# A change to a kernel

A Trainium2 kernel in Tile. Each change is traced through the code before it is run; then its result is given, and at the end why.

## The inputs

From the reference program:

~~~python
kernel_name = 'mk_adj_preln_d2_adj_512_650f68'
~~~

The reference program's inputs, by name, type and shape:

~~~text
x: float32 [2708, 512]
adj: float32 [2708, 2708]
L0_gnn_W: float32 [8, 512, 64]
L0_gnn_b: float32 [8, 64]
L0_gnn_a_self: float32 [8, 64]
L0_gnn_a_neigh: float32 [8, 64]
L1_gnn_W1: float32 [512, 64]
L1_gnn_W2: float32 [64, 64]
L1_gnn_W3: float32 [512, 64]
L1_gnn_U1: float32 [2, 512, 512]
L1_gnn_U2: float32 [2, 512, 512]
L1_gnn_U3: float32 [2, 512, 512]
L1_gnn_gamma: float32 [512]
L1_gnn_beta: float32 [512]
~~~

## The kernel

This version passes the check below. Parts that the changes do not touch are left out, as marked.

~~~python
import math
from contextlib import ExitStack
import concourse.bass as bass
import concourse.tile as tile
from concourse import mybir
from concourse.masks import make_identity
from concourse._compat import with_exitstack
F32 = mybir.dt.float32
BF16 = mybir.dt.bfloat16
I32 = mybir.dt.int32
U8 = mybir.dt.uint8
F32R = mybir.dt.float32r
AF = mybir.ActivationFunctionType
OP = mybir.AluOpType
AX = mybir.AxisListType
PSUM = bass.MemoryType.PSUM
DRAM = bass.MemoryType.DRAM
PE = mybir.EngineType.PE
ACT = mybir.EngineType.Activation
DVE = mybir.EngineType.DVE
SP = mybir.EngineType.SP
P = 128
LEAKY_ALPHA = 0.2
LN_EPS = 1e-5
P_NUC = 0.9
X_LO = math.exp(-4.0)
X_HI = 1.003
BISECT_STEPS = 28
GUESS = ((0.715, -0.82, 0.4), (0.711, -0.798, 0.392))
ABOUT = ((0.88, 1.0, 1.12), (0.84, 0.93, 1.0, 1.07, 1.16))
LOOKS = ((0, 0), (0, 1))
CURVE = 0.4
CAP = 0.06
AIM = (4.0, 8.0)
ROUNDS = ((2, 2), (4, 3))
MORE_ROUNDS = 3
NEXT = (8, 16)
TINY = 2.0 ** -80
ROUND = 1.5 * 2.0 ** 23
# ... lines 40 to 59 left out
):
    nc = tc.nc
    N, D = x.shape
    H, _, DH = w_gat.shape
    DA = w1.shape[1]
    STEPS = u1.shape[0]
    assert D == H * DH == 512 and STEPS == 2 and DA == 64
    KD = D // P
    NT = -(-N // P)
    rows = [min(P, N - i * P) for i in range(NT)]
    cols = [slice(i * P, i * P + rows[i]) for i in range(NT)]
    NFULL = N // P
    NCH = -(-N // 512)
    CW = -(-(-(-N // NCH)) // 4) * 4
    chunks = [(c, min(c + CW, N)) for c in range(0, N, CW)]
    TG = 4
    tgroups = [list(range(g, min(g + TG, NT))) for g in range(0, NT, TG)]
    G = 2
    pairs = [list(range(g, min(g + G, NT))) for g in range(0, NT, G)]
    quads = [list(range(g, min(g + 2 * G, NT))) for g in range(0, NT, 2 * G)]
    dram = ctx.enter_context(tc.tile_pool(name="dram", bufs=1, space=DRAM))
    const = ctx.enter_context(tc.tile_pool(name="const", bufs=1))
    xb_d = dram.tile([N, D], F32, name="xb_d")
    va_d = dram.tile([N, D], F32, name="va_d")
    y_d = dram.tile([N, D], F32, name="y_d")
    kq_d = [dram.tile([P, 2, NT * P], F32, name=f"kq_d{s}") for s in range(STEPS)]
    s_d = dram.tile([NT * P, NT * P], F32, name="s_d")
    vhl_d = dram.tile([NT * P, 2, D], F32, name="vhl_d")
    fhl_d = dram.tile([NT * P, 2, D], F32, name="fhl_d")
    bhl_d = dram.tile([NT * P, 2, D], F32, name="bhl_d")
    tt_d = [dram.tile([P, KD, 2 * G * P], F32, name=f"tt_d{i}") for i in range(len(quads))]
    xa_d = dram.tile([N, D], F32, name="xa_d")
    en_d = dram.tile([H, N], F32, name="en_d")
    rank_d = dram.tile([NT * P], BF16, name="rank_d")
    ident = const.tile([P, P], F32, name="ident")
    make_identity(nc, ident)
    nhalf = const.tile([P, 1], F32, name="nhalf")
    nc.vector.memset(nhalf, -0.5)
    rsum = const.tile([P, NT], F32, name="rsum")
    csum = const.tile([P, NT], F32, name="csum")
    rinv = const.tile([P, NT], F32, name="rinv")
    cinv = const.tile([P, NT], F32, name="cinv")
    ratio = const.tile([P, NT], F32, name="ratio")
    def row_bcast(ap, n):
        return bass.AP(tensor=ap.tensor, offset=ap.offset, ap=[[0, P], [1, n]])
    def moments(pool, src, pr):
        st = pool.tile([P, 6], F32, name="ln_st")
        mv = pool.tile([P, 2], F32, name="ln_mv")
        rs = pool.tile([P, 1], F32, name="ln_rs")
        nc.vector.bn_stats(st[:pr], src)
        nc.vector.bn_aggr(mv[:pr], st[:pr])
        nc.gpsimd.tensor_scalar(rs[:pr], mv[:pr, 1:2], LN_EPS, None, op0=OP.add)
        nc.gpsimd.tensor_tensor(rs[:pr], rs[:pr], nhalf[:pr], OP.pow)
        return mv[:pr, 0:1], rs[:pr]
    def transposed(pool, psum, src, pr, name):
        pt = psum.tile([P, KD, P], F32, name="t")
        for k in range(KD):
            nc.tensor.transpose(pt[:, k, :pr], src[:pr, k * P:(k + 1) * P], ident[:pr, :pr])
        dst = pool.tile([P, KD, P], F32, name=name)
        nc.scalar.copy(dst[:, :, :pr], pt[:, :, :pr])
        return dst
    kw = const.tile([P, KD, 2 * DA], F32, name="kw")
    def project(pool, pk, v_t, t, s, bufs=None):
        pr = rows[t]
        for k in range(KD):
            nc.tensor.matmul(pk[:, :pr], lhsT=kw[:, k, :], rhs=v_t[:, k, :pr], start=(k == 0), stop=(k == KD - 1))
        big = pool.tile([P, P], F32, name="kq_b", bufs=bufs)
        hl = pool.tile([P, 2, P], F32, name="kq_hl", bufs=bufs)
# ... lines 128 to 136 left out
    def split_rows(pool, eng, x, t, to):
        pr = rows[t]
        hl = pool.tile([P, 2, D], F32, name="split_hl")
        if pr < P:
            nc.gpsimd.memset(hl, 0.0)
        nc.vector.tensor_scalar(hl[:pr, 0].bitcast(I32), x.bitcast(I32), -4096, None, op0=OP.bitwise_and)
        eng.tensor_tensor(hl[:pr, 1], x, hl[:pr, 0], op=OP.subtract)
        nc.gpsimd.dma_start(out=to[t * P:(t + 1) * P], in_=hl)
    C = 1.0 - LEAKY_ALPHA
    DV = DH + 1
    HG = 4
    hgroups = [list(range(g, min(g + HG, H))) for g in range(0, H, HG)]
    NB = -(-NT // TG)
# ... lines 150 to 153 left out
    with ExitStack() as l0:
        big = l0.enter_context(tc.tile_pool(name="l0", bufs=1))
        fw = big.tile([P, NT, H, DV], F32, name="fw")
        kk = big.tile([P, NT, H], F32, name="kk")
        b_b = big.tile([P, D], F32, name="b_b")
        fsum = big.tile([P, D], F32, name="fsum")
        lone = big.tile([P, NT], F32, name="lone")
        lone_n = big.tile([P, NT], F32, name="lone_n")
        cpart = big.tile([P, NT, len(tchunks)], F32, name="cpart")
        nc.sync.dma_start(out=b_b, in_=row_bcast(b_gat, D))
        beta_b = big.tile([P, D], F32, name="beta_b")
        nc.sync.dma_start(out=beta_b, in_=row_bcast(beta, D))
        with tc.tile_pool(name="l0w", bufs=1) as wp, tc.tile_pool(name="l0p", bufs=2) as pp, \
                tc.tile_pool(name="l0ps", bufs=2, space=PSUM) as ps:
            def cleared(t):
                pr = rows[t]
                xt = pp.tile([P, D], F32, name="xt", bufs=3)
                nc.sync.dma_start(out=xt[:pr], in_=x[cols[t], :])
                h = pp.tile([P, D], F32, name="h", bufs=3)
                mean, rs = moments(pp, xt[:pr], pr)
                nc.vector.tensor_scalar(h[:pr], xt[:pr], mean, rs, op0=OP.subtract, op1=OP.mult)
                nc.gpsimd.tensor_scalar(h[:pr], h[:pr], 0.0, None, op0=OP.max)
                return h
            hts = [cleared(t) for t in range(min(2, NT))]
            w_sb = wp.tile([P, KD, D], F32, name="w_sb")
# ... lines 179 to 183 left out
            wa = wp.tile([P, KD, 2 * H], F32, name="wa")
            for i, vec in enumerate((a_self, a_neigh)):
                v_b = pp.tile([P, D], F32, name="v_b")
                nc.sync.dma_start(out=v_b, in_=row_bcast(vec, D))
                for k in range(KD):
                    prod = pp.tile([P, D], F32, name="prod")
# ... lines 190 to 194 left out
            w1_sb = wp.tile([P, KD, DA], F32, name="w1_sb")
            w2_sb = wp.tile([DA, DA], F32, name="w2_sb")
            w1_t = wp.tile([DA, KD, P], F32, name="w1_t")
            nc.sync.dma_start(out=w1_sb, in_=w1.rearrange("(k p) a -> p k a", p=P))
            nc.sync.dma_start(out=w2_sb, in_=w2)
            pw_t = ps.tile([P, KD, P], F32, name="tp")[:DA]
# ... lines 201 to 203 left out
            pw = ps.tile([P, D], F32, name="pf")[:, :KD * DA].rearrange("p (k a) -> p k a", k=KD)
# ... lines 205 to 207 left out
            hs = wp.tile([P, KD, NT], F32, name="hs")
            for t in range(NT):
                pr = rows[t]
                h = hts[t]
                pt = ps.tile([P, KD, P], F32, name="tp")
                h_t = pp.tile([P, KD, P], F32, name="h_t")
# ... lines 214 to 220 left out
                pf = ps.tile([P, D], F32, name="pf")
                pe = ps.tile([P, 2 * H], F32, name="pe")
# ... lines 223 to 230 left out
                if t % TG == 0:
                    es = pp.tile([P, TG, H], F32, name="es")
# ... lines 233 to 235 left out
                if t % TG == TG - 1 or t == NT - 1:
                    pr_t = ps.tile([TG * H, P], F32, name="pr_t")
                    nc.tensor.transpose(pr_t, es.rearrange("p t h -> p (t h)"), ident)
                    r_t = pp.tile([TG * H, P], F32, name="r_t")
# ... lines 240 to 246 left out
            hsum = wp.tile([P, KD], F32, name="hsum")
            nc.vector.tensor_reduce(hsum, hs, axis=AX.X, op=OP.add)
            psum_f = ps.tile([P, D], F32, name="pf")
            for k in range(KD):
                hsum_b = pp.tile([P, P], F32, name="hsum_b")
# ... lines 252 to 255 left out
        adjp = l0.enter_context(tc.tile_pool(name="l0adj", bufs=2))
        rbp = l0.enter_context(tc.tile_pool(name="l0r", bufs=2))
        tp = l0.enter_context(tc.tile_pool(name="l0t", bufs=10))
        work = l0.enter_context(tc.tile_pool(name="l0work", bufs=2))
        small = l0.enter_context(tc.tile_pool(name="l0small", bufs=3))
        halves = l0.enter_context(tc.tile_pool(name="l0halves", bufs=1))
        ps_o = l0.enter_context(tc.tile_pool(name="l0pso", bufs=6, space=PSUM))
        ps_t = l0.enter_context(tc.tile_pool(name="l0pst", bufs=1, space=PSUM))
        def row_sums(t):
            pr = rows[t]
            arow = adjp.tile([P, N], F32, name="arow", bufs=1)
            nc.sync.dma_start(out=arow[:pr], in_=adj[cols[t], :])
            nc.scalar.activation(arow[:pr], arow[:pr], AF.Copy, accum_out=rsum[:pr, t:t + 1])
            nc.gpsimd.tensor_scalar(lone[:pr, t:t + 1], rsum[:pr, t:t + 1], 0.0, None, op0=OP.is_equal)
            nc.gpsimd.tensor_scalar(lone_n[:pr, t:t + 1], lone[:pr, t:t + 1], float(N), None, op0=OP.mult)
        def shares(grp, n0, cw):
            r_b = rbp.tile([P, HG, 512], F32, name="r_b")
            nc.sync.dma_start(
                out=r_b[:, :len(grp), :cw],
                in_=bass.AP(tensor=en_d.tensor, offset=en_d.offset + grp[0] * N + n0,
                            ap=[[0, P], [N, len(grp)], [1, cw]]))
            return r_b
        def finished(t, o_t, c0, bank, final):
# ... lines 279 to 281 left out
            def turned():
                xt = work.tile([P, D], F32, name="xt0", bufs=3)
                nc.sync.dma_start(out=xt[:pr], in_=x[cols[t], :])
                held.append(xt)
                for g, grp in enumerate(hgroups):
                    pn = bank(g)
                    pns.append(pn[:, :HG * DV].rearrange("p (h d) -> p h d", h=HG))
                    for i, hd in enumerate(grp):
                        nc.tensor.transpose(pns[g][:pr, i, :], o_t[:, hd, c0:c0 + pr], ident[:DV, :DV])
            def shared():
                den = small.tile([P, H], F32, name="den")
                rden = small.tile([P, H], F32, name="rden")
                o = work.tile([P, D], F32, name="o", bufs=3)
# ... lines 295 to 307 left out
            def normed():
                xt, o = held
                nc.vector.scalar_tensor_tensor(o[:pr], o[:pr], 0.0, xt[:pr], op0=OP.max, op1=OP.add)
                if final:
                    nc.vector.tensor_copy(xt[:pr], o[:pr])
                held.extend(moments(small, o[:pr], pr))
                if not final:
                    with_beta(o)
            def with_beta(o):
                xt = held[0]
                nc.gpsimd.tensor_add(xt[:pr], o[:pr], beta_b[:pr])
                nc.gpsimd.dma_start(out=xb_d[cols[t], :], in_=xt[:pr])
            def cleared():
                _, o, mean, rs = held
                v = work.tile([P, D], F32, name="v", bufs=3)
                held.append(v)
                nc.vector.tensor_scalar(o[:pr], o[:pr], mean, rs, op0=OP.subtract, op1=OP.mult)
                nc.scalar.activation(v[:pr], o[:pr], AF.Relu)
                nc.gpsimd.dma_start(out=va_d[cols[t], :], in_=v[:pr])
            def asked():
                v = held[4]
                pt = bank(0).rearrange("p (k d) -> p k d", k=KD)
                for k in range(KD):
                    nc.tensor.transpose(pt[:, k, :pr], v[:pr, k * P:(k + 1) * P], ident[:pr, :pr])
                v_t = work.tile([P, KD, P], F32, name="v_t", bufs=2)
                nc.scalar.copy(v_t[:, :, :pr], pt[:, :, :pr])
                if not final:
                    split_rows(halves, nc.gpsimd, v[:pr], t, vhl_d)
                project(halves, bank(1), v_t, t, 0, bufs=TG)
            def rest():
                split_rows(halves, nc.vector, held[4][:pr], t, vhl_d)
                with_beta(held[0])
            return [turned, shared, normed, cleared, asked] + [rest] * final
        later = {}
        for ci, tiles in enumerate(tchunks):
# ... lines 343 to 346 left out
            for t in range(NT):
                pr = rows[t]
                a_c.append(adjp.tile([P, 512], F32, name="a_c", bufs=NT + 2))
                nc.sync.dma_start(out=a_c[t][:pr, :cw], in_=adj_t[cols[t], n0:n1])
                s_c = small.tile([P, 512], F32R, name="s_c", bufs=4)
# ... lines 352 to 363 left out
            o_t = work.tile([DV, H, 512], F32, name="o_t", bufs=1)
            for grp, r_b in zip(hgroups, r_bs):
                po = [ps_o.tile([P, 512], F32, name="po")[:DV] for _ in grp]
                for t in range(NT):
                    pr = rows[t]
                    for i, hd in enumerate(grp):
                        e = tp.tile([P, 512], F32, name="e")
# ... lines 371 to 379 left out
            for i, t in enumerate(tiles):
                if final:
                    bank = lambda g: ps_o.tile([P, 512], F32, name="po")
                else:
                    bank = lambda g: ps_t.tile([P, 512], F32, name=f"pn{g}")
# ... lines 385 to 401 left out
    sides = const.tile([P, 2, G], F32, name="sides")
    nc.vector.memset(sides[:, 0], 0.0)
    nc.vector.memset(sides[:, 1], 1.0)
    powers = const.tile([P, STEPS, 2, G], F32, name="powers")
# ... lines 406 to 409 left out
    for s in range(STEPS):
        for k in set(LOOKS[s]):
            about[s, k] = const.tile([P, len(ABOUT[k]), G], F32, name=f"about{s}{k}")
            for j, m in enumerate(ABOUT[k]):
                nc.vector.memset(about[s, k][:, j], -(m * math.exp(GUESS[s][2])) ** 4)
    quarter = const.tile([P, max(len(a) for a in ABOUT), G], F32, name="quarter")
    nc.vector.memset(quarter, 0.25)
    weights = const.tile([P, G + 1], F32, name="weights")
    for i in range(G + 1):
        nc.vector.memset(weights[:, i:i + 1], float(1 << i))
    down = const.tile([P, 1], F32, name="down")
    below_d = const.tile([P, P], BF16, name="below_d")
    with tc.tile_pool(name="ramps", bufs=1) as pool:
        ones = pool.tile([P, P], F32, name="ones")
        across = pool.tile([P, P], F32, name="across")
# ... lines 425 to 428 left out
    MA = max(len(a) for a in ABOUT)
    class Logits:
        def __init__(self, pools, s, grp, keys, rank):
            self.pools, self.s, self.grp, self.keys, self.rank = pools, s, grp, keys, rank
            self.p = []
            self.first = grp is pairs[0]
            self.about = about[s, LOOKS[s][not self.first]]
            self.na = self.about.shape[1]
            self.quarter = quarter[:, :self.na]
        def queries(self):
            _, small, _ = self.pools
            self.q = []
            for t in self.grp:
                q = small.tile([P, 2, P], F32R, name="q_t", bufs=2 * G)
                for i in range(2):
                    nc.sync.dma_start(out=q[i * DA:(i + 1) * DA].bitcast(F32),
                                      in_=kq_d[self.s][DA:, :, t * P:(t + 1) * P])
                self.q.append(q)
        def products(self):
            wide, small, ps_l = self.pools
            for q, t in zip(self.q, self.grp):
                pr = rows[t]
                p = wide.tile([P, N], F32, name="p", bufs=4)
                for c0, c1 in chunks:
                    pl = ps_l.tile([P, 512], F32, name="t")
                    for i in range(2):
                        nc.tensor.matmul(pl[:, :c1 - c0], lhsT=q[:, i], rhs=self.keys[:, c0:c1],
                                         start=(i == 0), stop=(i == 1))
                    nc.scalar.copy(p[:pr, c0:c1], pl[:pr, :c1 - c0])
                self.p.append(p)
        def exp(self, looks=True):
            _, small, _ = self.pools
            gp = nc.gpsimd
            NA = self.na
            grp = self.grp
            self.sums = small.tile([P, 2, G], F32, name="sums")
            self.tot, self.half = self.sums[:, 0], self.sums[:, 1]
            self.pts = small.tile([P, MA, 3, G], F32, name="pts")[:, :NA]
            self.th = small.tile([P, MA, G], F32, name="th_a")[:, :NA]
            self.thr, self.top, self.cap = (small.tile([P, G], F32, name=n) for n in ("thr", "top", "cap"))
            self.nth = small.tile([P, MA, G], F32, name="nth", bufs=1)[:, :NA]
            self.above = small.tile([P, MA, G], F32, name="above", bufs=1)[:, :NA]
            self.signs = small.tile([P, MA, G], F32, name="signs", bufs=1)[:, :NA]
# ... lines 472 to 475 left out
            nmx = small.tile([P, 2, G], F32, name="nmx1")
# ... lines 477 to 479 left out
            def over(i, func, **kw):
                pr = rows[self.grp[i]]
                junk = small.tile([P, N], U8, name="junk_a", bufs=1)
                nc.scalar.activation(junk[:pr], self.p[i][:pr], func, **kw)
            def root(i, pr):
                nc.scalar.mul(nmx[:pr, 1, i:i + 1], nmx[:pr, 0, i:i + 1], 0.5)
                over(i, AF.Exp, scale=0.5, bias=nmx[:pr, 1, i:i + 1], accum_out=self.half[:pr, i:i + 1])
            def full(i, pr):
                nc.scalar.activation(self.p[i][:pr], self.p[i][:pr], AF.Exp, bias=nmx[:pr, 0, i:i + 1],
                                     accum_out=self.tot[:pr, i:i + 1])
            def points():
                x0 = small.tile([P, 2, G], F32, name="x0")
                gp.tensor_tensor(x0, self.sums, powers[:, self.s], op=OP.pow)
                gp.tensor_tensor(x0[:, 0], x0[:, 0], x0[:, 1], op=OP.mult)
                gp.tensor_tensor(self.nth, x0[:, 0].unsqueeze(1).to_broadcast([P, NA, G]), self.about, op=OP.mult)
                gp.tensor_scalar(self.nth, self.nth, -(X_LO * 1.2) ** 4, -0.9995 ** 4, op0=OP.min, op1=OP.max)
                gp.tensor_scalar(self.th, self.nth, -1.0, None, op0=OP.mult)
                gp.tensor_tensor(self.pts[:, :, 0], self.th, self.quarter, op=OP.pow)
                gp.tensor_scalar(self.thr, self.tot, P_NUC, None, op0=OP.mult)
                gp.tensor_scalar(self.top, self.tot, 1.0 + CURVE, None, op0=OP.mult)
                gp.tensor_scalar(self.cap, self.tot, CAP, None, op0=OP.mult)
            def masses():
                gp.tensor_scalar(self.signs, self.signs, 0.5, 0.5 * N, op0=OP.mult, op1=OP.add)
                gp.tensor_tensor(self.signs, self.signs, self.th, op=OP.mult)
                gp.tensor_tensor(self.pts[:, :, 2], self.signs, self.above, op=OP.add)
# ... lines 505 to 513 left out
                            def look(i=i, j=j, pr=rows[t], func=func, to=to):
                                over(i, func, bias=self.nth[:pr, j, i:i + 1], accum_out=to[:pr, j, i:i + 1])
# ... lines 516 to 518 left out
    class Opened:
        def __init__(self, lg, looked, junk):
# ... lines 521 to 524 left out
            def vec(name, *shape, dtype=F32):
                return small.tile([P, *shape, G], dtype, name=name, bufs=2)
# ... lines 527 to 536 left out
        def aim(self, dst, th):
            v, lg = nc.vector, self.lg
            v.scalar_tensor_tensor(dst, th, AIM[lg.s], lg.cap, op0=OP.mult, op1=OP.min)
            v.scalar_tensor_tensor(dst, lg.tot, 1.0 - P_NUC + CURVE, dst, op0=OP.mult, op1=OP.add)
            v.reciprocal(dst, dst)
        def mass(self, i, pr, th, dst):
            p = self.lg.p[i][:pr]
            nc.vector.scalar_tensor_tensor(self.junk_b[:pr], p, th, p, op0=OP.is_ge, op1=OP.mult, accum_out=dst)
        def ready(self):
            v, lg = nc.vector, self.lg
            if lg.ragged:
                v.memset(self.cur, 0.0)
            pg, NA = lg.pts[:, :, 1], lg.na
            v.tensor_tensor(pg, lg.top.unsqueeze(1).to_broadcast([P, NA, G]), lg.pts[:, :, 2], op=OP.subtract)
            self.aim(self.g0, lg.th[:, lg.na // 2])
# ... lines 552 to 570 left out
        def point(self, aims):
# ... lines 572 to 582 left out
            if aims:
                v.tensor_copy(fr, self.g0)
                self.aim(self.g0, th)
                v.tensor_tensor(fr, fr, self.g0, op=OP.subtract)
                v.tensor_tensor(ends[:, :, 1], ends[:, :, 1], fr.unsqueeze(1).to_broadcast([P, 2, G]), op=OP.add)
    def search(lg, o, junk, early, late, then=None):
        (wide, small, _), grp, ps_, tot, thr, s = lg.pools, lg.grp, lg.p, lg.tot, lg.thr, lg.s
        v = nc.vector
        nx = NEXT[s]
        begins = o is None
        if begins:
            o = Opened(lg, False, junk)
            for j in range(lg.na):
                for x in o.tiles:
                    o.mass(*x, lg.th[:x[1], j, x[0]:x[0] + 1], lg.pts[:x[1], j, 2, x[0]:x[0] + 1])
            o.ready()
            o.bracket()
        tiles, aim, mass = o.tiles, o.aim, o.mass
        ends, cur, th, g0, side, d, fr = o.ends, o.cur, o.th, o.g0, o.side, o.d, o.fr
        junk_b = o.junk_b
        keep = [wide.tile([P, N], F32, name="keep") for _ in tiles]
        def vec(name, *shape, dtype=F32):
            return small.tile([P, *shape, G], dtype, name=name, bufs=1)
        def rounds(n, aim_at=None):
            for it in range(n):
                if not (it == 0 and aim_at is not None and o.pointed):
                    o.point(it in (aim_at or ()))
                if begun:
                    begun.pop()()
                if it == 0 and s and aim_at is not None:
                    begun.append(early())
                for i, pr in tiles:
                    mass(i, pr, th[:pr, i:i + 1], cur[:pr, 2, i:i + 1])
                v.tensor_tensor(fr, lg.top, cur[:, 2], op=OP.subtract)
                v.reciprocal(fr, fr)
                v.tensor_tensor(cur[:, 1], fr, g0, op=OP.subtract)
                v.scalar_tensor_tensor(side, cur[:, 1].unsqueeze(1).to_broadcast([P, 2, G]), 0.0, sides,
                                       op0=OP.is_ge, op1=OP.not_equal)
                v.copy_predicated(ends, side.unsqueeze(2).to_broadcast([P, 2, 3, G]),
                                  cur.unsqueeze(1).to_broadcast([P, 2, 3, G]))
                if it == 0 and not s and aim_at is not None:
                    begun.append(early())
# ... lines 625 to 631 left out
        def choose():
            v.tensor_tensor(low, ends[:, 0, 2], thr, op=OP.is_lt)
            v.tensor_copy(kept[:, 0], ends[:, 1, 0])
            v.tensor_copy(kept[:, 1], ends[:, 1, 2])
            v.copy_predicated(kept[:, 0], low, ends[:, 0, 0])
            v.copy_predicated(kept[:, 1], low, ends[:, 0, 2])
            v.tensor_mul(th, kept[:, 0], kept[:, 0])
            v.tensor_mul(th, th, th)
        choose()
        vn = small.tile([P, G, nx], F32, name="vn", bufs=1)
        sn = small.tile([P, G, nx], F32, name="sn", bufs=1)
        left = vec("left")
        eighth = small.tile([P, G, nx // 8], F32, name="eighth", bufs=1)
        cut = vec("cut")
        den = small.tile([P, G], F32, name="den1")
# ... lines 647 to 651 left out
        flag = small.tile([P, 32], F32, name="flag", bufs=1)
        flag_t = small.tile([P, 32], F32, name="flag_t", bufs=1)
        code = small.tile([P, 1], F32, name="code", bufs=1)
        code_i = small.tile([P, 1], I32, name="code_i", bufs=1)
# ... lines 656 to 659 left out
        def kept_from(i, pr):
            v.scalar_tensor_tensor(keep[i][:pr], ps_[i][:pr], cut[:pr, i:i + 1], ps_[i][:pr],
                                   op0=OP.is_ge, op1=OP.mult, accum_out=den[:pr, i:i + 1])
        def kept_ranked(i, pr):
            v.tensor_scalar(junk_b[:pr], lg.rank[:pr], room[:pr, i:i + 1], TINY, op0=OP.is_ge, op1=OP.mult)
            v.scalar_tensor_tensor(junk_b[:pr], ps_[i][:pr], cut[:pr, i:i + 1], junk_b[:pr],
                                   op0=OP.subtract, op1=OP.is_ge)
            v.scalar_tensor_tensor(keep[i][:pr], junk_b[:pr], 1.0, ps_[i][:pr],
                                   op0=OP.mult, op1=OP.mult, accum_out=den[:pr, i:i + 1])
# ... lines 669 to 715 left out
        def finish(go):
# ... lines 717 to 728 left out
            rest = small.tile([P, G, nx], F32, name="rest", bufs=1)
# ... lines 730 to 821 left out
        rden = small.tile([P, G], F32, name="rden1")
        v.reciprocal(rden, den)
        return (keep, rden), nxt[0]
    big = ctx.enter_context(tc.tile_pool(name="big", bufs=1))
    va = big.tile([P, NT, D], F32, name="va")
    keys = big.tile([P, N], F32R, name="keys")
    for s in range(STEPS):
        last = s == STEPS - 1
        with ExitStack() as st:
            wide = st.enter_context(tc.tile_pool(name=f"s{s}wide", bufs=2, reuse_waits="tile"))
            sp = st.enter_context(tc.tile_pool(name=f"s{s}sp", bufs=4 if last else 3, reuse_waits="tile"))
            work = st.enter_context(tc.tile_pool(name=f"s{s}work", bufs=2, reuse_waits="tile"))
            up = st.enter_context(tc.tile_pool(name=f"s{s}u", bufs=2, reuse_waits="tile"))
            parts = None if last else st.enter_context(tc.tile_pool(name=f"s{s}parts", bufs=2, reuse_waits="tile"))
            small = st.enter_context(tc.tile_pool(name=f"s{s}small", bufs=2, reuse_waits="tile"))
            ps_t = st.enter_context(tc.tile_pool(name=f"s{s}pst", bufs=2, space=PSUM, reuse_waits="tile"))
            ps_a = st.enter_context(tc.tile_pool(name=f"s{s}psa", bufs=2, space=PSUM, reuse_waits="tile"))
            ps_s = st.enter_context(tc.tile_pool(name=f"s{s}pss", bufs=1, space=PSUM, reuse_waits="tile"))
# ... lines 840 to 843 left out
            if last:
                also = st.enter_context(tc.tile_pool(name="s1also", bufs=1))
            rank = also.tile([P, N], BF16, name="rank") if last else None
            def values():
                for t in range(NT):
                    nc.sync.dma_start(out=va[:rows[t], t, :], in_=(xa_d if last else va_d)[cols[t], :])
            if last:
                g_b = also.tile([P, D], F32, name="g_b")
                nc.sync.dma_start(out=g_b, in_=row_bcast(gamma, D))
            def part(half, b):
                if b // 2 >= len(quads):
                    return []
                quad = quads[b // 2]
                first = b % 2 == 0
                w = len(quad) * P
                hl_d = (fhl_d if first else bhl_d) if last else vhl_d
                steps = []
                def product(c):
                    if c == 0:
                        half[:] = [ps_s.tile([P, D], F32, name=f"q{i}") for i in range(len(quad) if last else KD)]
                    if c == NT // 4 and last and first:
                        across_t.append(work.tile([P, KD, 2 * G * P], F32, name="tt", bufs=1))
                        nc.sync.dma_start(out=across_t[-1][:, :, :w], in_=tt_d[b // 2][:, :, :w])
                    hl = sp.tile([P, 2, D], F32R, name="hl", bufs=3)
                    nc.sync.dma_start(out=hl.bitcast(F32), in_=hl_d[c * P:(c + 1) * P])
                    s_r = sp.tile([P, 2 * G * P], F32R, name="s_r")
                    nc.sync.dma_start(out=s_r[:, :w].bitcast(F32),
                                      in_=s_d[c * P:(c + 1) * P, quad[0] * P:quad[0] * P + w])
                    for j in range(len(half)):
                        for h in range(2):
                            if last:
                                nc.tensor.matmul(half[j], lhsT=s_r[:, j * P:(j + 1) * P], rhs=hl[:, h],
                                                 start=(c == 0 and h == 0), stop=(c == NT - 1 and h == 1))
                            else:
                                nc.tensor.matmul(half[j][:, :w], lhsT=hl[:, h, j * P:(j + 1) * P], rhs=s_r[:, :w],
                                                 start=(c == 0 and h == 0), stop=(c == NT - 1 and h == 1))
                def across():
                    tt = work.tile([P, KD, 2 * G * P], F32, name="tt", bufs=1)
                    for k in range(KD):
                        nc.scalar.copy(tt[:, k, :w], half[k][:, :w])
                    nc.gpsimd.dma_start(out=tt_d[b // 2][:, :, :w], in_=tt[:, :, :w])
                    across_t.append(tt)
                def through(u, k, start):
                    if start and k == 0:
                        half[:] = [ps_s.tile([P, D], F32, name=f"q{i}") for i in range(len(quad))]
                    u_k = up.tile([P, D], F32, name="u_k", bufs=2 if last else 3)
                    nc.sync.dma_start(out=u_k, in_=u[k * P:(k + 1) * P, :])
                    for j in range(len(quad)):
                        nc.tensor.matmul(half[j], lhsT=across_t[-1][:, k, j * P:(j + 1) * P], rhs=u_k,
                                         start=(start and k == 0), stop=(start and k == KD - 1))
                def scaled(inv, to, now):
                    paced(pending, len(pending))
                    for j, t in enumerate(quad):
                        pr = rows[t]
                        x = work.tile([P, D], F32, name="xe", bufs=4)
                        nc.scalar.activation(x[:pr], half[j][:pr], AF.Copy, scale=inv[:pr, t:t + 1])
                        pending.append(lambda x=x, t=t, pr=pr: split_rows(parts, nc.vector, x[:pr], t, to))
                    if now:
                        paced(pending, len(pending))
                def summed(j, inv):
                    t = quad[j]
                    pr = rows[t]
                    z = work.tile([P, D], F32, name="z", bufs=6)
                    nc.sync.dma_start(out=z[:pr], in_=y_d[cols[t], :])
                    x = work.tile([P, D], F32, name="xe", bufs=3)
                    nc.scalar.activation(x[:pr], half[j][:pr], AF.Copy, scale=inv[:pr, t:t + 1])
                    nc.gpsimd.tensor_tensor(z[:pr], z[:pr], x[:pr], op=OP.add)
                    if first:
                        nc.gpsimd.dma_start(out=y_d[cols[t], :], in_=z[:pr])
                    else:
                        spread_z[t] = z
                js = range(len(quad))
                if last:
                    u, inv = (u1[0], rinv) if first else (u2[0], cinv)
                    for c in range(NT):
                        k = KD - 1 - (NT - 1 - c) // 3
                        if k >= 0 and (NT - 1 - c) % 3 == 0:
                            steps.append(lambda k=k: through(u, k, False))
                        steps.append(lambda c=c: product(c))
                    steps += [lambda j=j: summed(j, inv) for j in js]
                    return steps
                if first:
                    return [lambda c=c: product(c) for c in range(NT)]
                steps.append(across)
                for u, inv, to, now in ((u1[1], rinv, fhl_d, b > 1), (u2[1], cinv, bhl_d, False)):
                    steps += [lambda k=k, u=u: through(u, k, True) for k in range(KD)]
                    steps.append(lambda inv=inv, to=to, now=now: scaled(inv, to, now))
                return steps
            across_t = []
            pending = []
            spread_z = {}
            stores = []
            def paced(steps, n):
                for step in steps[:n]:
                    step()
                del steps[:n]
            def attended(grp, keep, rden, fills, others, first=3):
                def turned(i, t, cs):
                    pr = rows[t]
                    pt = ps_t.tile([P, TG, P], F32, name="t")
                    at = work.tile([P, TG, P], F32, name="at")
                    for j, c in enumerate(cs):
                        nc.tensor.transpose(pt[:rows[c], j, :pr], keep[i][:pr, cols[c]], ident[:pr, :pr])
                    full = sum(rows[c] == P for c in cs)
                    for r, j0, j1 in ((P, 0, full), (rows[cs[-1]], full, len(cs))):
                        if j0 < j1:
                            nc.scalar.copy(at[:r, j0:j1, :pr], pt[:r, j0:j1, :pr])
                    return at
# ... lines 952 to 954 left out
                for n, (i, t, cs) in enumerate(steps):
                    pr = rows[t]
                    nxt = turned(*steps[n + 1]) if n + 1 < len(steps) else None
                    if n == 8:
                        paced(stores, len(stores))
                    if n >= first:
                        paced(fills, 1 + i if last else 1 if n > 8 else 2)
                    if cs[0] == 0:
                        pa = ps_a.tile([P, D], F32, name="a")
                    for j, c in enumerate(cs):
                        nc.tensor.matmul(pa[:pr], lhsT=at[:rows[c], j, :pr], rhs=va[:rows[c], c, :],
                                         start=(c == 0), stop=(c == NT - 1))
                    paced(others, 1 if not last else i)
                    if not last and i and cs[0] == TG:
                        out_[0] = transposed(up, ps_t, out_[0], rows[grp[0]], "v_t")
                    if cs[-1] == NT - 1:
                        x = work.tile([P, D], F32, name="yo" if last else "xa")
                        nc.scalar.activation(x[:pr], pa[:pr], AF.Copy, scale=rden[:pr, i:i + 1])
                        if last:
                            nc.gpsimd.tensor_tensor(x[:pr], x[:pr], spread_z.pop(t)[:pr], op=OP.add)
                        out_.append(x)
                    at = nxt
                    yield
                return out_
            def rest_of(work_):
                while True:
                    try:
                        next(work_)
                    except StopIteration as done_:
                        return done_.value
            def mixed(grp, xa, others, fills, final=False):
                if not final:
                    paced(others, 2)
                v_t = [xa[0] if len(grp) > 1 else transposed(up, ps_t, xa[0], rows[grp[0]], "v_t")]
                v_t += [transposed(up, ps_t, xa[i], rows[grp[i]], "v_t") for i in range(1, len(grp))]
                if final:
                    for i, t in enumerate(grp):
                        project(small, ps_t.tile([P, 512], F32, name="t"), v_t[i], t, s + 1)
                for n in (1, 0):
                    pz = [ps_a.tile([P, D], F32, name="a") for _ in grp]
                    for k in range(KD):
                        u_k = up.tile([P, D], F32, name="u_k", bufs=3)
# ... lines 997 to 1002 left out
                    for i, t in enumerate(grp):
                        pr = rows[t]
                        y = work.tile([P, D], F32, name="yo", bufs=4)
                        nc.scalar.copy(y[:pr], pz[i][:pr])
                        if n == 0:
                            nc.gpsimd.tensor_tensor(y[:pr], y[:pr], va[:pr, t, :], op=OP.add)
                        nc.gpsimd.dma_start(out=(xa_d if n else y_d)[cols[t], :], in_=y[:pr])
                    if n and not final:
                        for i, t in enumerate(grp):
                            project(small, ps_t.tile([P, 512], F32, name="t"), v_t[i], t, s + 1)
            def normed(t, y):
                pr = rows[t]
                mean, rs = moments(small, y[:pr], pr)
                xb = work.tile([P, D], F32, name="xw", bufs=2)
                nc.sync.dma_start(out=xb[:pr], in_=xb_d[cols[t], :])
                def rest():
                    nc.vector.scalar_tensor_tensor(y[:pr], y[:pr], mean, g_b[:pr], op0=OP.subtract, op1=OP.mult)
                    nc.vector.scalar_tensor_tensor(y[:pr], y[:pr], rs, xb[:pr], op0=OP.mult, op1=OP.add)
                    stores.append(lambda: nc.sync.dma_start(out=out[cols[t], :], in_=y[:pr]))
                return rest
            def ranks(junk):
                same = wide.tile([P, N], F32, name="keep")
                mask = wide.tile([P, N], F32, name="keep").bitcast(BF16)[:, :(NT + 1) * P]
                own = small.tile([P, NT], F32, name="own", bufs=1)
                rk = small.tile([P, NT], F32, name="rk", bufs=1)
                ramp = sp.tile([P, 2 * G * P], F32R, name="s_r")[:, :P]
                nc.vector.tensor_copy(ramp, down.to_broadcast([P, P]))
                nc.vector.memset(mask[:, :NT * P], 1.0)
                nc.vector.tensor_copy(mask[:, NT * P:], below_d)
                for c0, c1 in chunks:
                    pl = ps_t.tile([P, 512], F32, name="t")
                    nc.tensor.matmul(pl[:, :c1 - c0], lhsT=ramp, rhs=keys[:, c0:c1], start=True, stop=True)
                    nc.scalar.copy(same[:, c0:c1], pl[:, :c1 - c0])
                for cs in tgroups:
                    pt = ps_t.tile([P, TG, P], F32, name="t")
                    for j, c in enumerate(cs):
                        nc.tensor.transpose(pt[:rows[c], j], same[:, cols[c]], ident)
                    full = [c for c in cs if rows[c] == P]
                    for r, c0, c1 in ((P, cs[0], cs[0] + len(full)), (rows[cs[-1]], cs[0] + len(full), cs[-1] + 1)):
                        if c0 < c1:
                            nc.scalar.copy(own[:r, c0:c1], pt[:r, c0 - cs[0]:c1 - cs[0], 0])
                def counted(ts):
                    for t in ts:
                        pr = rows[t]
                        w = t * P + pr
                        o = (NT - t) * P
                        nc.vector.scalar_tensor_tensor(junk[:pr, :w], same[:pr, :w], own[:pr, t:t + 1],
                                                       mask[:pr, o:o + w], op0=OP.is_equal, op1=OP.mult,
                                                       accum_out=rk[:pr, t:t + 1])
                def spread():
                    pt = ps_t.tile([P, TG, P], F32, name="t")
                    nc.tensor.transpose(pt[:NT, 0], rk, ident)
                    rk_t = sp.tile([P, 2 * G * P], F32R, name="s_r").bitcast(BF16)[:NT, :P]
                    nc.scalar.copy(rk_t, pt[:NT, 0])
                    nc.sync.dma_start(out=rank_d.rearrange("(t p) -> t p", p=P), in_=rk_t)
                    nc.sync.dma_start(out=rank, in_=row_bcast(rank_d, N))
                nc.vector.memset(rk, 0.0)
                return lambda: counted(range(NT)), spread
            pools = (wide, small, ps_t)
            NP = len(pairs)
# ... lines 1063 to 1090 left out
                    def early(g=g):
                        if g + 2 < NP:
                            fills.extend(lg[g + 2].exp())
                        return lambda: paced(pending, len(pending))
                    def late(g=g):
                        if g >= 0:
                            mixed(pairs[g], rest_of(att), others, fills, g == NP - 1)
                            while others or fills:
                                paced(others, 2)
                                paced(fills, 1)
                            return
                        paced(others, 1)
                        paced(fills, 2 * G + 1)
                        while others:
                            paced(others, KD + 1)
                            paced(fills, G)
                        looks.extend(fills)
# ... lines 1108 to 1116 left out
            def last_step():
# ... lines 1118 to 1135 left out
                def early():
                    fills.extend(lg[1].exp())
                    return lambda: None
                def late():
                    paced(queue, 4)
                    paced(fills, 2 * G + 3)
                    paced(queue, block - 4)
                    paced(fills, 4)
                    paced(queue, 2 * G)
                    paced(fills, len(fills))
                    paced(queue, block)
                    paced(queue, 2 * G)
# ... lines 1148 to 1151 left out
                for g in range(NP):
                    fills = []
                    if g + 2 < NP:
                        lg[g + 2].products()
                    if g + 3 < NP:
                        lg[g + 3].queries()
                    norms = [normed(t, y) for t, y in done]
                    att = attended(pairs[g], *ready, fills, queue, 2)
                    def early(g=g):
                        if g + 2 < NP:
                            fills.extend(lg[g + 2].exp())
                        return lambda: [rest() for rest in norms]
                    def late(g=g):
                        done[:] = zip(pairs[g], rest_of(att))
                        for n in range(7):
                            paced(queue, 3)
                            paced(fills, 2)
                        paced(fills, len(fills))
                    if g + 1 < NP:
                        opened = Opened(lg[g + 1], True, junk)
                        opened.bracket()
                        ready, _ = search(lg[g + 1], opened, junk, early, late)
                    else:
                        for rest in norms:
                            rest()
# ... lines 1177 to 1180 left out
            with tc.manual_schedule(engines={PE, ACT, DVE, SP}):
                junk = wide.tile([P, -(-N // 4) * 2], F32, name="junk", bufs=1)
                last_step() if last else first_step()
_INS = ['x', 'adj', 'adj_t', 'L0_gnn_W', 'L0_gnn_b', 'L0_gnn_a_self', 'L0_gnn_a_neigh',
        'L1_gnn_W1', 'L1_gnn_W2', 'L1_gnn_W3', 'L1_gnn_U1', 'L1_gnn_U2', 'L1_gnn_U3',
        'L1_gnn_gamma', 'L1_gnn_beta']
_OUTS = [((2708, 512), 'float32')]
def kernel(**inputs):
# ... lines 1189 to 1195 left out
    for name in _INS:
# ... lines 1197 to 1199 left out
        args.append(nc.dram_tensor(f"in_{name}_dram", a.shape, _mybir.dt.from_np(a.dtype), kind="ExternalInput").ap())
    for i, (shape, dtype) in enumerate(_OUTS):
        dt = _mybir.dt.from_np(_np.dtype(dtype))
        args.append(nc.dram_tensor(f"out_{i}_dram", shape, dt, kind="ExternalOutput").ap())
# ... lines 1204 to 1209 left out
~~~

## The check

Each version is built for the chip and then run in the instruction-level simulator with its race detector on. The run must end, and the outputs must be finite and agree with the reference within bounds. A version can fail by a data race, a semaphore race, a deadlock, NaN or inf, wrong values, a read of memory that it has not written, or a refusal by the build. The simulator fills memory that was never written with NaN and refuses most reads of bytes that still belong to an earlier tile. Tile gives a tile its slot at its first write; tiles of one tag take their slots in the order in which the code first writes them, while other ready work may be reordered; a deadlock over slots is found when the kernel is built.

## Change 1, to the kernel above

~~~diff
--- before.py
+++ after.py
@@ -600,7 +600,7 @@
         tiles, aim, mass = o.tiles, o.aim, o.mass
         ends, cur, th, g0, side, d, fr = o.ends, o.cur, o.th, o.g0, o.side, o.d, o.fr
         junk_b = o.junk_b
-        keep = [wide.tile([P, N], F32, name="keep") for _ in tiles]
+        keep = [wide.tile([P, N], F32, name="keep", bufs=3 if s else 2) for _ in tiles]
         def vec(name, *shape, dtype=F32):
             return small.tile([P, *shape, G], dtype, name=name, bufs=1)
         def rounds(n, aim_at=None):
@@ -861,9 +861,6 @@
                 def product(c):
                     if c == 0:
                         half[:] = [ps_s.tile([P, D], F32, name=f"q{i}") for i in range(len(quad) if last else KD)]
-                    if c == NT // 4 and last and first:
-                        across_t.append(work.tile([P, KD, 2 * G * P], F32, name="tt", bufs=1))
-                        nc.sync.dma_start(out=across_t[-1][:, :, :w], in_=tt_d[b // 2][:, :, :w])
                     hl = sp.tile([P, 2, D], F32R, name="hl", bufs=3)
                     nc.sync.dma_start(out=hl.bitcast(F32), in_=hl_d[c * P:(c + 1) * P])
                     s_r = sp.tile([P, 2 * G * P], F32R, name="s_r")
@@ -888,8 +885,13 @@
                         half[:] = [ps_s.tile([P, D], F32, name=f"q{i}") for i in range(len(quad))]
                     u_k = up.tile([P, D], F32, name="u_k", bufs=2 if last else 3)
                     nc.sync.dma_start(out=u_k, in_=u[k * P:(k + 1) * P, :])
+                    if last:
+                        t_k = work.tile([P, 2 * G * P], F32, name="tk", bufs=2)
+                        nc.sync.dma_start(out=t_k[:, :w], in_=tt_d[b // 2][:, k, :w])
+                    else:
+                        t_k = across_t[-1][:, k]
                     for j in range(len(quad)):
-                        nc.tensor.matmul(half[j], lhsT=across_t[-1][:, k, j * P:(j + 1) * P], rhs=u_k,
+                        nc.tensor.matmul(half[j], lhsT=t_k[:, j * P:(j + 1) * P], rhs=u_k,
                                          start=(start and k == 0), stop=(start and k == KD - 1))
                 def scaled(inv, to, now):
                     paced(pending, len(pending))
@@ -903,15 +905,14 @@
                 def summed(j, inv):
                     t = quad[j]
                     pr = rows[t]
-                    z = work.tile([P, D], F32, name="z", bufs=6)
+                    z = work.tile([P, D], F32, name="z", bufs=3)
                     nc.sync.dma_start(out=z[:pr], in_=y_d[cols[t], :])
                     x = work.tile([P, D], F32, name="xe", bufs=3)
                     nc.scalar.activation(x[:pr], half[j][:pr], AF.Copy, scale=inv[:pr, t:t + 1])
                     nc.gpsimd.tensor_tensor(z[:pr], z[:pr], x[:pr], op=OP.add)
-                    if first:
-                        nc.gpsimd.dma_start(out=y_d[cols[t], :], in_=z[:pr])
-                    else:
-                        spread_z[t] = z
+                    nc.gpsimd.dma_start(out=y_d[cols[t], :], in_=z[:pr])
+                    if not first:
+                        whole.add(t)
                 js = range(len(quad))
                 if last:
                     u, inv = (u1[0], rinv) if first else (u2[0], cinv)
@@ -931,7 +932,7 @@
                 return steps
             across_t = []
             pending = []
-            spread_z = {}
+            whole = set()
             stores = []
             def paced(steps, n):
                 for step in steps[:n]:
@@ -955,23 +956,27 @@
                 for n, (i, t, cs) in enumerate(steps):
                     pr = rows[t]
                     nxt = turned(*steps[n + 1]) if n + 1 < len(steps) else None
-                    if n == 8:
+                    if n == 4:
                         paced(stores, len(stores))
                     if n >= first:
-                        paced(fills, 1 + i if last else 1 if n > 8 else 2)
+                        paced(fills, 2 if last else 1 if n > 8 else 2)
                     if cs[0] == 0:
                         pa = ps_a.tile([P, D], F32, name="a")
                     for j, c in enumerate(cs):
                         nc.tensor.matmul(pa[:pr], lhsT=at[:rows[c], j, :pr], rhs=va[:rows[c], c, :],
                                          start=(c == 0), stop=(c == NT - 1))
-                    paced(others, 1 if not last else i)
+                    paced(others, 1 if not last else 2)
                     if not last and i and cs[0] == TG:
                         out_[0] = transposed(up, ps_t, out_[0], rows[grp[0]], "v_t")
                     if cs[-1] == NT - 1:
                         x = work.tile([P, D], F32, name="yo" if last else "xa")
                         nc.scalar.activation(x[:pr], pa[:pr], AF.Copy, scale=rden[:pr, i:i + 1])
                         if last:
-                            nc.gpsimd.tensor_tensor(x[:pr], x[:pr], spread_z.pop(t)[:pr], op=OP.add)
+                            while t not in whole:
+                                paced(others, 1)
+                            z = work.tile([P, D], F32, name="z", bufs=3)
+                            nc.sync.dma_start(out=z[:pr], in_=y_d[cols[t], :])
+                            nc.gpsimd.tensor_tensor(x[:pr], x[:pr], z[:pr], op=OP.add)
                         out_.append(x)
                     at = nxt
                     yield
@@ -1021,8 +1026,8 @@
                     stores.append(lambda: nc.sync.dma_start(out=out[cols[t], :], in_=y[:pr]))
                 return rest
             def ranks(junk):
-                same = wide.tile([P, N], F32, name="keep")
-                mask = wide.tile([P, N], F32, name="keep").bitcast(BF16)[:, :(NT + 1) * P]
+                same = wide.tile([P, N], F32, name="keep", bufs=3)
+                mask = wide.tile([P, N], F32, name="keep", bufs=3).bitcast(BF16)[:, :(NT + 1) * P]
                 own = small.tile([P, NT], F32, name="own", bufs=1)
                 rk = small.tile([P, NT], F32, name="rk", bufs=1)
                 ramp = sp.tile([P, 2 * G * P], F32R, name="s_r")[:, :P]
@@ -1163,8 +1168,8 @@
                         return lambda: [rest() for rest in norms]
                     def late(g=g):
                         done[:] = zip(pairs[g], rest_of(att))
-                        for n in range(7):
-                            paced(queue, 3)
+                        for n in range(3):
+                            paced(queue, 1)
                             paced(fills, 2)
                         paced(fills, len(fills))
                     if g + 1 < NP:
~~~

### Trace

**Step 1. Hunks in order.**
1. `search`: tag `keep` in `wide` gets 3 slots in the second step and 2 in the first.
2. `product`: the load of a whole `tt` tile from `tt_d` goes.
3. `through`: in the last step a new tag `tk` ([128, 512] F32, 2 slots) is loaded per `k`. Otherwise `t_k = across_t[-1][:, k]`.
4. `summed`: `z` goes from 6 slots to 3. Both halves now store to `y_d`, and the second adds `t` to `whole`.
5. `spread_z` becomes the set `whole`.
6. `attended`: stores run at `n == 4`, pacing of `fills` and `others` changes, and `z` is reloaded from `y_d` after a `while` loop.
7. `ranks`: `keep` gets `bufs=3`.
8. `late` in `last_step`: fewer queue steps.

**Step 2. Sizes.** N = 2708, so NT = 22, `rows[21]` = 20, KD = 4, and there are 11 pairs and 6 quads, the last quad having 2 tiles. The six transpose groups have 4, 4, 4, 4, 4 and 2 tiles. A pair therefore gives 12 trips of `attended` if its left-out step list is tile by group.

**Step 3. Space in the last step.** The extra `keep` slot adds 2708 × 4 = 10832 B. The old `tt` frees 4 × 512 × 4 = 8192 B, `tk` adds 2 × 2048 = 4096 B, and three `z` slots free 6144 B. The net is 10832 + 4096 − 8192 − 6144 = +592 B, plus padding of a few bytes. Adding up the printed large tiles comes near the roughly 208 KiB limit that the Trainium skill's SBUF page gives. Several small tiles and lines 840 to 843 are left out, so the total cannot be formed. Growth is small, but a refusal for space stays possible. The first step keeps 2 slots (`3 if s else 2`) and does not grow.

**Step 4. Is the tag `keep` consistent?** In step s = 1, `search` asks for 3, and `ranks` asks for 3 twice. In s = 0 the pool default was 2 and the request is 2. Every printed request within one pool agrees. The left-out part of `finish` may name the tag, which is not guessed at.

**Step 5. Can `keep` starve?** The passing code had two slots, so pair g+1's writes had to find pair g's reads already issued by `rest_of(att)` in `late`. A third slot lets the first write of pair g+1 start earlier and takes no slot away. In `ranks`, `same` and `mask` hold two slots until `counted`, and a third is now spare. Each consumer still reads its own tile, `keep[i][:pr]`, which `kept_from` or `kept_ranked` writes. Nothing starves.

**Step 6. Does `tk` hold the right bytes?** `tt_d[b // 2][:, :, :w]` is written by `across` in the first step, for all four k. The new load reads `tt_d[b // 2][:, k, :w]` into `t_k[:, :w]`. At quad 0, w = 512 and j runs 0 to 3, using columns 0 to 511. At quad 5, w = 256 and j runs 0 to 1, using columns 0 to 255. No unwritten column is read. The stationary operand is [128, 128] F32 in SBUF, and `u_k` is F32, both legal.

**Step 7. Trips of `through` in the last step.** The condition `(NT - 1 - c) % 3 == 0` gives c = 12, 15, 18 and 21 for k = 0, 1, 2 and 3. All come after `product(0)` has opened the group with `start`, and before `product(21)` closes it with `stop`. The odd part formerly reused the even part's `tt`, and now loads the same bytes again since `b // 2` is equal. Two `tk` slots suffice because each slot's only readers are the matmuls of the same call. The first step's `across_t[-1][:, k]` sliced by j is the old expression unchanged.

**Step 8. Three `z` slots.** In `summed`, z is loaded, added to on GpSimd, and stored, all in one step. No z is held for a later pair any more, because `spread_z` is gone. In `attended`, z is loaded and read by the add immediately after. Every accessor of an older z therefore precedes the next z's first write in the code, so a slot wait points backward only. No cycle over `z` closes.

**Step 9. Is `y_d` ordered?** The even part reads `y_d`, adds, and stores it. The odd part does the same, then marks `whole.add(t)`. `attended` reads `y_d[cols[t], :]` on SP. The Trainium skill's DMA page says queue order does not order two DMAs, so a semaphore is needed. `y_d` is a Tile DRAM tile, and the tracked write-then-read on that tile supplies the wait. The mark is made while tracing, after the store is traced, so the read comes later in the code than the final store. The value is the same F32 data that `spread_z` held.

**Step 10. Can `while t not in whole` spin on an empty list?** `paced` on an empty list does nothing, so that would hang the build. `others` is `queue`, whose construction is in the left-out part of `last_step`. The old `spread_z.pop(t)` already demanded that odd-part `summed` had run for t. Pacing before was 6 × 0 + 6 × 1 = 6 plus 7 × 3 = 21, which is 27 per pair. Now it is 12 × 2 = 24 plus 3 × 1 = 3, also 27. A part has 22 + 4 + 4 = 30 steps. Where pacing falls short, the loop draws the missing steps. For the last tile, t = 21, the marking step is the odd part's j = 1 of quad 5. The loop ends so long as `queue` holds it, as the old pop needed.

**Step 11. Is the drawing inside `attended` safe for PSUM and engines?** The drawn steps use `q{i}`, each freed by its own `summed` activation earlier in the queue. Tag `a` in `ps_a` was just evacuated by `nc.scalar.activation(x[:pr], pa[:pr], ...)`. `nxt` was made before, so no half-built group is broken. PE, ACT and SP run in code order, and each wait met is on earlier code.

**Step 12. Stores at `n == 4`.** `normed`'s `rest` fills `stores`. It runs through `early`'s lambda in `search`, or directly for the last pair, before the generator is drained. The `yo` of the new pair is first written at n = 5. The previous pair's two `yo` tiles, in a two-slot tag, are now stored before that rather than at n = 8. The waits on `yo` become strictly easier.

**Step 13. Fills.** Ten paced trips now issue 20, and `late` issues the rest, ending with `paced(fills, len(fills))`. Order inside the list is kept, and all are issued before `late` returns. The data they read, the products of pair g+2, were traced before the generator ran.

**Step 14. Weighing.** No certain fault was found. The riskiest new access is the SP read of `y_d` in `attended`, closed by `while t not in whole` together with Tile's tracking of the DRAM tile. What remains open is the 592 B of growth close to the space limit, and the left-out queue construction. The forecast is that the version passes, with a space refusal as the likeliest miss.

Verdict before the run: it passes the check (chance of passing: 79 in 100).

### Result

The version passed the check.

## Why change 1 passed

A near version deadlocked:

~~~text
DeadlockException: Deadlock detected!
Tile yo_30228 (needed by I-30229, InstActivation from kernel.py::973) is waiting for a slot of tag 'yo' (without tag= or offset=, a tile's tag is its name) of pool 's1work' (bufs=2); all of that tag's slots are held by yo_28876, yo_29112.
Tile z_30276 (needed by I-30277, InstDMACopy from kernel.py::909) is waiting for a slot of tag 'z' (without tag= or offset=, a tile's tag is its name) of pool 's1work' (bufs=3); all of that tag's slots are held by z_30230, z_30249, z_30255.
If the tiles on a line above must be live at the same time, raise bufs= for their tag or give some of them another tag.
  line 1209, in kernel: with _tile.TileContext(nc) as tc:
~~~

From that version to this one:

~~~diff
--- before.py
+++ after.py
@@ -957,5 +957,5 @@
                     pr = rows[t]
                     nxt = turned(*steps[n + 1]) if n + 1 < len(steps) else None
-                    if n == 8:
+                    if n == 4:
                         paced(stores, len(stores))
                     if n >= first:
~~~

The easiest place to break is tag `yo` in the last step, which has two slots. A pair has two tiles of six groups each, so if the left-out step list goes tile by group, `x` is first written at n = 5, while both slots hold the previous pair's `y`. Those are freed only by the `out` stores waiting in `stores`. The line `if n == 4:` traces these stores on SP before that write.

The near version has `n == 8`. There the activation into yo_30228 waits for a store that stands later on SP. The add that frees z_30230 needs that activation. z_30249 and z_30255 are likely held by `summed` adds, whose `xe` activations stand behind the blocked one on ACT. The next load, z_30276, finds no slot in three and blocks SP ahead of the store: a cycle.

The ids fit two `summed` steps at n = 6 and one at n = 7. PE, ACT, DVE and SP keep code order (`manual_schedule`); the rule comes from the code and the message.

The earlier kernel also had `n == 8`. Likely protection: `paced(others, ... i)` drew only one queue step at each of n = 6 and 7, `attended` loaded no `z`, and `z` had six slots.

On a chip. No chip run of this version is shown, and a pass in the simulator leaves that open.

The trace in hindsight. Step 12 decided it: it puts the stores at n = 4 before the first `yo` write at n = 5. It calls the waits only "strictly easier"; the near run shows that, with the new pacing and three `z` slots, the move is necessary. Step 14 named the `y_d` read as riskiest instead, and step 8 looked at `z` without its link to `yo`.

Step 10 is false in "A part has 22 + 4 + 4 = 30 steps" as a general count: the last quad has two tiles, so 22 + 4 + 2 = 28. The totals 27 and 27, the 592 B and the twelve trips recount correctly.

The pass settles the open space doubt of step 3 and the queue doubt of step 10, which rested on left-out lines.

To carry over. When a change lowers a tag's slots and adds loads on an in-order queue, check whether any store that frees another tag's slot stands behind those loads, and is traced only after the write that needs the slot.
